# A change to a kernel

A Trainium2 kernel in Tile. Each change is traced through the code before it is run; then its result is given, and at the end why.

## The inputs

From the reference program:

~~~python
kernel_name = 'mk_macaron_d1_jaxref_r4_2dcbd9'
~~~

The reference program's inputs, by name, type and shape:

~~~text
L0_attn_x: float32 [8, 512, 512]
L0_attn_Wq: float32 [512, 1024]
L0_attn_Wk: float32 [512, 256]
L0_attn_Wv: float32 [512, 128]
L0_attn_Wo: float32 [512, 512]
L0_attn_lq1: float32 [16, 32]
L0_attn_lq2: float32 [16, 32]
L0_attn_lk1: float32 [16, 32]
L0_attn_lk2: float32 [16, 32]
L0_attn_rms_w: float32 [32]
L0_ffn_router_w: float32 [512, 16]
L0_ffn_router_b: float32 [16]
L0_ffn_expert_w: float32 [512, 512]
L0_ffn_expert_b: float32 [512]
~~~

## The kernel

This version passes the check below.

~~~python
from contextlib import ExitStack
from types import SimpleNamespace
import concourse.bass as bass
import concourse.tile as tile
from concourse import mybir
from concourse._compat import with_exitstack
from concourse.masks import make_identity
F32 = mybir.dt.float32
I32 = mybir.dt.int32
AF = mybir.ActivationFunctionType
ALU = mybir.AluOpType
AX = mybir.AxisListType
PSUM = bass.MemoryType.PSUM
P = 128
B, S, E = 8, 512, 512
NT = B * S // P
TPB = S // P
EC = E // P
H, KVH, D = 16, 4, 32
R = H // KVH
NEXP = 16
TOPK = B * S // NEXP
LAM_INIT = 0.8 - 0.6 * 1.0
LN_EPS = 1e-5
RMS_EPS = 1e-8
BIG = 1e30
C_COSQ, C_SINQ, C_COSK, C_SINK = 0, S, 2 * S, 3 * S
C_SWAP = 4 * S
C_BLK = C_SWAP + P
C_LOW = C_BLK + P
C_SEG = C_LOW + P
C_ALL = C_SEG + B
@with_exitstack
def macaron_kernel(
    ctx: ExitStack,
    tc: tile.TileContext,
    x: bass.AP,
    wq: bass.AP,
    wk: bass.AP,
    wv: bass.AP,
    wo: bass.AP,
    lq1: bass.AP,
    lq2: bass.AP,
    lk1: bass.AP,
    lk2: bass.AP,
    rms_w: bass.AP,
    router_w: bass.AP,
    router_b: bass.AP,
    expert_w: bass.AP,
    expert_b: bass.AP,
    consts: bass.AP,
    out: bass.AP,
):
    nc = tc.nc
    xt = x.rearrange("b (i p) e -> b p i e", p=P)
    outt = out.rearrange("b (i p) e -> b p i e", p=P)
    keep = ctx.enter_context(tc.tile_pool(name="keep", bufs=1))
    x_sb = [keep.tile([P, TPB, E], F32, name=f"x{b}", tag=f"x{b}") for b in range(B)]
    rb_sb = keep.tile([P, NEXP], F32, name="rb_sb")
    nc.gpsimd.dma_start(rb_sb, router_b.partition_broadcast(P))
    cst = keep.tile([P, 2 * S], F32, name="cst")
    cosk, sink = cst[:, :S], cst[:, S:]
    ident = keep.tile([P, P], F32, name="ident")
    make_identity(nc, ident)
    mpos = keep.tile([P, S], F32, name="mpos")
    nc.gpsimd.memset(mpos, 0.0)
    nc.gpsimd.affine_select(
        out=mpos, in_=mpos, compare_op=ALU.is_ge, fill=BIG, base=S - P, pattern=[[-1, S]],
        channel_multiplier=1,
    )
    hsum = keep.tile([P, 4], F32, name="hsum")
    nc.gpsimd.memset(hsum, 1.0 / D)
    for base, mult in ((0, 1), (D - 1, -1)):
        nc.gpsimd.affine_select(
            out=hsum, in_=hsum, compare_op=ALU.is_ge, fill=0.0, base=base,
            pattern=[[-D * mult, 4]], channel_multiplier=mult,
        )
    ln_eps = keep.tile([P, 1], F32, name="ln_eps")
    nc.gpsimd.memset(ln_eps, LN_EPS)
    sum4 = keep.tile([P, NEXP], F32, name="sum4")
    def pool(name, side):
        stack = ExitStack()
        p = stack.enter_context(tc.tile_pool(name=name, bufs=1, side=side, reuse_waits="tile"))
        return SimpleNamespace(tile=p.tile, close=stack.close)
    banks = ctx.enter_context(tc.tile_pool(name="ps", bufs=1, space=PSUM))
    turns = {}
    def bank(of, name, shape=(P, S)):
        n = turns[of] = turns.get(of, -1) + 1
        return banks.tile(list(shape), F32, name=name, tag=f"b{of[n % len(of)]}")
    MISC = (6, 7)
    PRE_UPDATES = {4: 2, 5: 1, 6: 1, 7: 1, 8: 1, 9: 1, 10: 1, 11: 2, 12: 2, 13: 3, 14: 3, 15: 3, 16: 3, 17: 4}
    PRE_PRODUCTS = {0: 4, 5: 3}
    EARLY = [
        ((0, 0, 1, 1), 1, (2, 2, 3, 3), (3, 3, 4, 4), 5, 6, (5, 6, 7, 8)),
        ((2, 2, 3, 3), 4, (5, 5, 6, 6), (6, 7, 7, 8), 9, 10, (9, 10, 11, 11)),
    ]
    DRAIN = (0, 0, 1, 1, 1, 1, 2, 2, 2, 2, 1, 1, 1)
    ctx.enter_context(tc.manual_schedule())
    tiny = ctx.enter_context(tc.tile_pool(name="tiny", bufs=2))
    wpool = pool("weights", "left")
    wq_sb = wpool.tile([P, EC, 2 * H * D], F32, name="wq_sb")
    wk_sb = wpool.tile([P, EC, 2 * KVH * D], F32, name="wk_sb")
    wv_sb = wpool.tile([P, EC, KVH * D], F32, name="wv_sb")
    wo_sb = keep.tile([P, 2, 2, E], F32, name="wo_sb")
    rms_sb = keep.tile([P, 1], F32, name="rms_sb")
    over = keep.tile([P, 2, 4, R], F32, name="over")
    nc.gpsimd.memset(over, -1.0)
    neglam = over.rearrange("p g (q a) r -> p (g q) a r", a=2)[:, :, 1, :]
    def load_weights():
        nc.sync.dma_start(cst, consts[:, C_COSK:C_SWAP])
        nc.sync.dma_start(wk_sb, wk.rearrange("(c p) n -> p c n", p=P))
        nc.sync.dma_start(wv_sb, wv.rearrange("(c p) n -> p c n", p=P))
        nc.sync.dma_start(wq_sb, wq.rearrange("(c p) n -> p c n", p=P))
        for g in range(KVH):
            nc.sync.dma_start(
                rms_sb[g * D : (g + 1) * D, :], rms_w.rearrange("(d o) -> d o", o=1)
            )
        wo_v = wo.rearrange("(rh rl gp par d) n -> par rh d gp rl n", rh=2, rl=2, gp=2, par=2)
        for par in range(2):
            for rh in range(2):
                p0 = (2 * par + rh) * D
                for gp in range(2):
                    nc.sync.dma_start(wo_sb[p0 : p0 + D, gp], wo_v[par, rh, :, gp])
    lsum = [keep.tile([P, H], F32, name=f"lsum{n}", tag=f"lsum{n}") for n in range(2)]
    lqk = {}
    def lambda_load(n, a, c):
        def do(pool):
            lqk[n] = [pool.tile([P, H, D], F32, name=f"l{m}t{n}", tag=f"l{m}t") for m in "qk"]
            nc.sync.dma_start(lqk[n][0], a.partition_broadcast(P))
            nc.sync.dma_start(lqk[n][1], c.partition_broadcast(P))
        return do
    def lambda_products(n):
        return lambda pool: nc.gpsimd.tensor_mul(lqk[n][0], lqk[n][0], lqk[n][1])
    def lambda_sums(n):
        return lambda pool: nc.vector.tensor_reduce(lsum[n], lqk[n][0], AX.X, ALU.add)
    def lambda_exp(n):
        return lambda pool: nc.scalar.activation(lsum[n], lsum[n], AF.Exp)
    def lambda_end(wp):
        nc.gpsimd.tensor_sub(lsum[1], lsum[1], lsum[0])
        nc.gpsimd.tensor_scalar(
            neglam, lsum[1].rearrange("p (g r) -> p g r", r=R), -LAM_INIT, None, ALU.add
        )
    def scale_wo_rows(wp):
        nc.gpsimd.tensor_scalar(rms_sb, rms_sb, 1.0 - LAM_INIT, None, ALU.mult)
    def scale_wo(q):
        def do(wp):
            nc.gpsimd.tensor_scalar(
                wo_sb[:, q // 2, q % 2], wo_sb[:, q // 2, q % 2], rms_sb, None, ALU.mult
            )
        return do
    prepare = {
        0: [lambda_load(0, lq1, lk1)],
        2: [lambda_products(0)],
        3: [lambda_sums(0), lambda_load(1, lq2, lk2)],
        4: [lambda_exp(0)],
        5: [lambda_products(1), scale_wo_rows],
        6: [lambda_sums(1), scale_wo(0), scale_wo(1)],
        7: [lambda_exp(1), lambda_end, scale_wo(2), scale_wo(3)],
    }
    def ffn(f):
        home, at = {}, {}
        buf, mvs, rstds, nmrs, xns, tps, lgps, lgT, lgs, held = ({} for _ in range(10))
        def new(kind, name, shape, dtype=F32, tag=None, **kw):
            return home[kind].tile(list(shape), dtype, name=f"{name}{f}", tag=tag or kind, **kw)
        def load():
            held["rwp"] = new("we", "rwp", [P, EC, 32], tag="rwp")
            nc.vector.memset(held["rwp"], 0.0)
            nc.sync.dma_start(
                held["rwp"][:, :, :NEXP], router_w.rearrange("(c p) n -> p c n", p=P)
            )
            held["we"] = new("we", "we", [P, EC, E])
            nc.sync.dma_start(held["we"], expert_w.rearrange("(c p) n -> p c n", p=P))
        def load_bias():
            held["eb"] = new("we", "eb", [P, E], tag="eb")
            nc.sync.dma_start(held["eb"], expert_b.partition_broadcast(P))
        def load_choice():
            held["sel"] = new("sel", "sel", [P, C_ALL - C_BLK])
            nc.sync.dma_start(held["sel"], consts[:, C_BLK:])
        def stats_tile(b, i):
            if i == 0:
                mvs[b] = tiny.tile([P, TPB, 2], F32, name=f"mv{f}_{b}", tag="mv")
            s6 = tiny.tile([P, 6], F32, name=f"s6{f}_{b}_{i}", tag="s6")
            nc.vector.bn_stats(s6, x_sb[b][:, i, :])
            nc.vector.bn_aggr(mvs[b][:, i, :], s6)
        def stats_root(b):
            rstds[b] = tiny.tile([P, TPB], F32, name=f"rstd{f}_{b}", tag="rstd", bufs=3)
            nc.scalar.activation(rstds[b], mvs[b][:, :, 1], AF.Ln, bias=ln_eps)
            nc.scalar.activation(rstds[b], rstds[b], AF.Exp, scale=-0.5)
        def stats_shift(b):
            nmrs[b] = tiny.tile([P, TPB], F32, name=f"nmr{f}_{b}", tag="nmr", bufs=3)
            nc.vector.scalar_tensor_tensor(
                nmrs[b], mvs[b][:, :, 0], -1.0, rstds[b], ALU.mult, ALU.mult
            )
        def stats(b):
            for i in range(TPB):
                stats_tile(b, i)
            stats_root(b)
            stats_shift(b)
        def normalise(b, tiles=range(TPB), engine=nc.gpsimd):
            first = None
            for i in tiles:
                xns[b, i] = new("xn", f"xn{b}_{i}_", [P, E], bufs=4)
                ins = engine.tensor_scalar(
                    xns[b, i], x_sb[b][:, i, :], rstds[b][:, i : i + 1], nmrs[b][:, i : i + 1],
                    ALU.mult, ALU.add,
                )
                first = first or ins
            return first
        def turn_pe(b, i):
            tps[b, i] = bank(at["tp"], f"tp{f}_{b}_{i}")
            xn = xns.pop((b, i))
            for c in range(EC):
                nc.tensor.transpose(
                    tps[b, i][:, c * P : (c + 1) * P], xn[:, c * P : (c + 1) * P], ident
                )
        def turn_put(b, i):
            if b not in buf:
                buf[b] = new(f"y{b}", f"y{b}_", [P, TPB, E])
            nc.scalar.copy(buf[b][:, i, :], tps.pop((b, i)))
        def turn(b, tiles):
            for i in tiles:
                turn_pe(b, i)
                turn_put(b, i)
        def logits_pe(b):
            lgps[b] = bank(at["lgp"], f"lgp{f}_{b}")
            xT = buf[b].rearrange("p i (c t) -> p c i t", c=EC)
            for c in range(EC):
                nc.tensor.matmul(
                    lgps[b][32 * c : 32 * (c + 1), :], held["rwp"][:, c, :], xT[:, c], start=True,
                    stop=True, tile_position=(0, 32 * c),
                )
        def logits_put(b):
            lgT[b] = new("lgT", f"lgT{b}_", [P, S], bufs=2)
            nc.scalar.copy(lgT[b], lgps.pop(b))
        def sums_pe(b):
            lgs[b] = bank(at["lg"], f"lg{f}_{b}", [P, TPB, NEXP])
            for i in range(TPB):
                nc.tensor.matmul(
                    lgs[b][:, i, :], lgT[b][:, i * P : (i + 1) * P], sum4, start=True, stop=True
                )
        def sums_put(b):
            if "l" not in held:
                held["l"] = new("l", "l", [P, B, TPB, NEXP])
            nc.vector.tensor_tensor(
                held["l"][:, b], lgs.pop(b), rb_sb.unsqueeze(1).to_broadcast([P, TPB, NEXP]),
                ALU.add,
            )
        products = [(b, i, c) for b in range(B) for i in range(TPB) for c in range(EC)]
        def product():
            b, i, c = products.pop(0)
            if c == 0:
                held["yps"] = bank(at["y"], f"yps{f}_{b}_{i}")
            nc.tensor.matmul(
                held["yps"], buf[b][:, i, c * P : (c + 1) * P], held["we"][:, c, :],
                start=(c == 0), stop=(c == EC - 1),
            )
            return (b, i, held["yps"]) if c == EC - 1 else None
        def product_put(b, i, yps):
            nc.scalar.copy(buf[b][:, i, :], yps)
        def product_bias(b, i):
            return nc.gpsimd.tensor_tensor(buf[b][:, i, :], buf[b][:, i, :], held["eb"], ALU.add)
        def expert(count):
            for _ in range(count):
                done = product() if products else None
                if done:
                    product_put(*done)
                    product_bias(*done[:2])
        def softmax(h):
            if h == 0:
                held["mx"] = new("mx", "mx", [P, B, TPB])
                held["pr"] = new("pr", "pr", [P, TPB, B, NEXP])
            s = slice(4 * h, 4 * h + 4)
            l, m = held["l"][:, s], held["mx"][:, s]
            l3 = l.rearrange("p b i n -> p (b i) n")
            m2 = m.rearrange("p b i -> p (b i)")
            ml = m2.unsqueeze(2).to_broadcast([P, 16, NEXP])
            nc.vector.tensor_reduce(m2, l3, AX.X, ALU.max)
            nc.vector.tensor_tensor(l3, l3, ml, ALU.subtract)
            nc.scalar.activation(l3, l3, AF.Exp)
            nc.vector.tensor_reduce(m2, l3, AX.X, ALU.add)
            nc.vector.reciprocal(m2, m2)
            nc.vector.tensor_tensor(
                held["pr"][:, :, s].rearrange("p i b n -> p b i n"), l,
                m.unsqueeze(3).to_broadcast([P, 4, TPB, NEXP]), ALU.mult,
            )
        def arrive(b, soon=-1):
            def first():
                turn(b, (0, 1))
                if b > 0:
                    expert(2)
            def second():
                turn(b, (2, 3))
                ahead = 2 if b > soon else 1
                if b + ahead < B:
                    stats(b + ahead)
                if b + 1 < B:
                    normalise(b + 1)
                if b > 0:
                    expert(1)
            def third():
                logits_pe(b)
                logits_put(b)
                expert(1 if b > 0 else 4)
                sums_pe(b)
                sums_put(b)
                if b == soon:
                    stats(b + 2)
                if b == 5:
                    softmax(0)
            return first, second, third
        def search(per_bit, behind):
            blk, low = held["sel"][:, :P], held["sel"][:, P : 2 * P]
            seg = held["sel"][:, C_SEG - C_BLK : C_SEG - C_BLK + B]
            softmax(1)
            expert(6)
            tp = bank(at["tp"], f"tps{f}", [P, TPB, P])
            for i in range(TPB):
                nc.tensor.transpose(
                    tp[:, i, :], held["pr"][:, i].rearrange("p b n -> p (b n)"), ident
                )
            expert(2)
            st = new("st", "sT", [P, S])
            nc.vector.tensor_copy(st, tp.rearrange("p i t -> p (i t)"))
            thr = tiny.tile([P, 1], I32, name=f"thr{f}", tag="thr", bufs=1)
            nc.vector.memset(thr, 0)
            gt = new("gt", "gt", [P, S])
            for bit in range(29, -1, -1):
                cand = tiny.tile([P, 1], I32, name=f"cand{f}_{bit}", tag="cand")
                nc.vector.tensor_scalar(cand, thr, 1 << bit, None, ALU.bitwise_or)
                cnt = tiny.tile([P, 1], F32, name=f"cnt{f}_{bit}", tag="cnt")
                nc.vector.tensor_scalar(
                    gt, st, cand.bitcast(F32), None, ALU.is_ge, ALU.add, accum_out=cnt
                )
                tot = bank(at["tot"], f"tot{f}_{bit}", [P, 1])
                nc.tensor.matmul(tot, blk, cnt, start=True, stop=True)
                expert(per_bit[bit % len(per_bit)])
                ge = tiny.tile([P, 1], I32, name=f"ge{f}_{bit}", tag="ge")
                nc.vector.tensor_scalar(ge, tot, TOPK - 0.5, None, ALU.is_ge)
                nc.vector.scalar_tensor_tensor(
                    thr, ge, bit, thr, ALU.logical_shift_left, ALU.bitwise_or
                )
            tf = thr.bitcast(F32)
            cg = tiny.tile([P, 1], F32, name=f"cg{f}", tag="cg", bufs=1)
            ce = tiny.tile([P, 1], F32, name=f"ce{f}", tag="ce", bufs=1)
            eq = new("eq", "eq", [P, S])
            nc.vector.tensor_scalar(eq, st, tf, None, ALU.is_equal, ALU.add, accum_out=ce)
            nc.vector.tensor_scalar(gt, st, tf, None, ALU.is_gt, ALU.add, accum_out=cg)
            expert(behind[0])
            tot = bank(at["tot"], f"tote{f}", [P, 1])
            nc.tensor.matmul(tot, low, ce, start=True, stop=False)
            nc.tensor.matmul(tot, blk, cg, start=False, stop=True)
            expert(behind[1])
            rank = new("rank", "rank", [P, S])
            nc.vector.tensor_tensor_scan(rank, eq, eq, 0.0, ALU.add, ALU.max)
            nc.vector.tensor_tensor(rank, rank, eq, ALU.mult)
            nc.vector.scalar_tensor_tensor(gt, st, tf, st, ALU.is_ge, ALU.mult)
            need = tiny.tile([P, 1], F32, name=f"need{f}", tag="need", bufs=1)
            nc.vector.tensor_scalar(need, tot, -1.0, float(TOPK), ALU.mult, ALU.add)
            nc.vector.tensor_scalar(need, need, 0.0, None, ALU.max)
            nc.vector.scalar_tensor_tensor(gt, rank, need, gt, ALU.is_le, ALU.mult)
            cps = bank(at["tot"], f"cps{f}", [P, TPB, B])
            for i in range(TPB):
                nc.tensor.matmul(
                    cps[:, i, :], gt[:, i * P : (i + 1) * P], seg, start=True, stop=True
                )
            held["wt"] = tiny.tile([P, TPB, B], F32, name=f"wt{f}", tag="wt", bufs=1)
            nc.vector.tensor_scalar(held["wt"], cps, 0.5, None, ALU.mult)
        def update(b, i):
            nc.vector.scalar_tensor_tensor(
                x_sb[b][:, i, :], buf[b][:, i, :], held["wt"][:, i, b : b + 1],
                x_sb[b][:, i, :], ALU.mult, ALU.add,
            )
        return SimpleNamespace(**{n: v for n, v in locals().items() if n != "f"})
    def attention(f0, f1, home, first_end, projections_end, drain):
        QSCALE = -1.0 / float(D) ** 0.5
        def misc(name):
            return bank(MISC, name)
        def norm_steps(at, b, st):
            mv = tiny.tile([P, TPB, 2], F32, name=f"mv{b}", tag="a_mv", bufs=1)
            rstd = tiny.tile([P, TPB], F32, name=f"rstd{b}", tag="a_rstd", bufs=1)
            nmr = tiny.tile([P, TPB], F32, name=f"nmr{b}", tag="a_nmr", bufs=1)
            hs, ps = {}, {}
            def stats(i):
                s6 = tiny.tile([P, 6], F32, name=f"s6_{b}_{i}", tag="a_s6")
                nc.vector.bn_stats(s6, x_sb[b][:, i, :])
                nc.vector.bn_aggr(mv[:, i, :], s6)
            def scale():
                nc.scalar.activation(rstd, mv[:, :, 1], AF.Ln, bias=ln_eps)
                nc.scalar.activation(rstd, rstd, AF.Exp, scale=-0.5)
            def shift():
                nc.vector.scalar_tensor_tensor(
                    nmr, mv[:, :, 0], -1.0, rstd, ALU.mult, ALU.mult
                )
            def apply(i):
                where, tag = home["h"]
                hs[i] = where.tile([P, E], F32, name=f"h{b}_{i}", tag=tag, bufs=2)
                return nc.gpsimd.tensor_scalar(
                    hs[i], x_sb[b][:, i, :], rstd[:, i : i + 1], nmr[:, i : i + 1],
                    ALU.mult, ALU.add,
                )
            def turn(i):
                ps[i] = misc(f"htp{b}_{i}")
                for c in range(EC):
                    nc.tensor.transpose(
                        ps[i][:, c * P : (c + 1) * P], hs[i][:, c * P : (c + 1) * P], ident
                    )
            def put(i):
                if i == 0:
                    st["hT"] = home["hT"].tile([P, EC, S], F32, name=f"hT{b}", tag="hT")
                nc.scalar.copy(
                    st["hT"][:, :, i * P : (i + 1) * P],
                    ps[i].rearrange("p (c t) -> p c t", c=EC),
                )
            for i in range(TPB):
                at((0, 0, 3, 3)[i], "dve", lambda i=i: stats(i))
                at((6, 7, 8, 9)[i], "pool", lambda i=i: apply(i))
                at((7, 8, 10, 10)[i], "short", lambda i=i: turn(i))
                at((7, 8, 10, 10)[i], "act mid", lambda i=i: put(i))
            at(4, "act", scale)
            at(5, "mid", shift)
        def value_steps(at, o, b, st):
            t = {}
            def pe(h):
                if h == 0:
                    t["ps"] = misc(f"vps{b}")
                for i in (2 * h, 2 * h + 1):
                    for c in range(EC):
                        nc.tensor.matmul(
                            t["ps"][:, i * P : (i + 1) * P],
                            st["hT"][:, c, i * P : (i + 1) * P], wv_sb[:, c, :],
                            start=(c == 0), stop=(c == EC - 1),
                        )
            def act():
                st["v"] = home["v"].tile([P, TPB, KVH * D], F32, name=f"v{b}", tag="v", bufs=2)
                nc.scalar.copy(st["v"].rearrange("p i d -> p (i d)"), t["ps"])
            at(o, "long", lambda: (pe(0), pe(1)))
            at(o + 1, "act mid", act)
        def rope_steps(at, o, b, gp, n, st):
            name = f"r{b}_{gp}_{n}"
            c0 = gp * P if n == 0 else (gp * R + n - 1) * P
            w = wk_sb if n == 0 else wq_sb
            t = {}
            def pe(h):
                if h == 0:
                    t["ps"] = misc(f"{name}_ps")
                for c in (2 * h, 2 * h + 1):
                    nc.tensor.matmul(
                        t["ps"], w[:, c, c0 : c0 + P], st["hT"][:, c, :],
                        start=(c == 0), stop=(c == EC - 1),
                    )
            def dve():
                f = 1.0 if n == 0 else QSCALE
                out = home[f"kq{gp}"].tile([P, S], F32, name=name, tag=f"kq{gp}_{n}")
                st["kq"][gp][n] = out
                nc.vector.scalar_tensor_tensor(out, t["ps"], f, cosk, ALU.mult, ALU.mult)
                by = home["by"].tile([P, S], F32, name=f"{name}_by", tag="by", bufs=2)
                nc.vector.scalar_tensor_tensor(by, t["ps"], -f, sink, ALU.mult, ALU.mult)
                t["sw"] = home["sw"].tile([P, S], F32, name=f"{name}_sw", tag="sw", bufs=2)
                to = t["sw"].rearrange("(h two) t -> two h t", two=2)
                of = by.rearrange("(h two) t -> two h t", two=2)
                for two in range(2):
                    nc.sync.dma_start(to[two], of[1 - two])
            def pool():
                out = st["kq"][gp][n]
                return nc.gpsimd.tensor_add(out, out, t["sw"])
            at(o, "long", lambda: (pe(0), pe(1)))
            at(o + 1, "mid", dve)
            at(o + 2, "pool", pool)
        def finish_steps(at, os, b, i, st):
            name = f"f{b}_{i}"
            t = {}
            def square():
                t["sq"] = home["sq"].tile([P, 4, P], F32, name=f"{name}_sq", tag="sq", bufs=2)
                t["u"] = tiny.tile([P, H], F32, name=f"{name}_u", tag="u")
                z2 = st["z2"][:, i * H : (i + 1) * H]
                nc.scalar.activation(t["sq"], st["aT"][i], AF.Square)
                nc.scalar.activation(t["u"], z2, AF.Square, scale=RMS_EPS**0.5)
            def sums():
                t["ss"] = misc(f"{name}_ss")
                for c in range(4):
                    nc.tensor.matmul(
                        t["ss"][:, c * 4 : (c + 1) * 4], t["sq"][:, c, :], hsum,
                        start=True, stop=True,
                    )
            def add_eps():
                nc.vector.tensor_tensor(t["u"], t["u"], t["ss"][:, :H], ALU.add)
            def root():
                nc.scalar.activation(t["u"], t["u"], AF.Ln)
                nc.scalar.activation(t["u"], t["u"], AF.Exp, scale=-0.5)
            def turn():
                t["f"] = misc(f"{name}_f")
                for c in range(4):
                    for q in range(4):
                        nc.tensor.matmul(
                            t["f"][q * D : (q + 1) * D, c * P : (c + 1) * P],
                            t["u"][:, 4 * c + q : 4 * c + q + 1].to_broadcast([P, D]), ident,
                            start=True, stop=True, tile_position=(0, q * D),
                        )
            def norm():
                t["an"] = home["sq"].tile([P, 4, P], F32, name=f"{name}_an", tag="sq", bufs=2)
                nc.vector.tensor_tensor(
                    t["an"], st["aT"][i], t["f"].rearrange("p (c q) -> p c q", c=4), ALU.mult
                )
            def pe(h):
                if h == 0:
                    t["o"] = misc(f"{name}_o")
                for c in (2 * h, 2 * h + 1):
                    nc.tensor.matmul(
                        t["o"], t["an"][:, c, :], wo_sb[:, c // 2, c % 2, :],
                        start=(c == 0), stop=(c == 3),
                    )
            def residual():
                nc.vector.tensor_add(x_sb[b][:, i, :], x_sb[b][:, i, :], t["o"])
            o0, o1, o2, o3, o4 = os
            at(o0, "act", square)
            at(o1, "short", sums)
            at(o1, "dve", add_eps)
            at(o1, "act", root)
            at(o3, "short", turn)
            at(o3, "dve", norm)
            at(o4, "long", lambda: (pe(0), pe(1)))
            at(o4 + 1, "mid", residual)
        def scores(u):
            i, n = u["i"], u["n"]
            kq = u["st"]["kq"][u["gp"]]
            u["sc"] = [
                bank((j,), f"sc{u['id']}_{j}")
                for j in range(4)
            ]
            for r, head in enumerate(u["heads"]):
                for j in range(4):
                    nc.tensor.matmul(
                        u["sc"][j][:, r * n : (r + 1) * n],
                        kq[1 + head][j * D : (j + 1) * D, i * P : (i + 1) * P],
                        kq[0][j * D : (j + 1) * D, :n], start=True, stop=True,
                    )
        def energies(u, js):
            n, nr = u["n"], u["nr"]
            if js[0] == 0:
                u["e"] = home["e"].tile([P, 4, S], F32, name=f"e{u['id']}", tag="e", bufs=2)
                u["nb"] = tiny.tile([P, 4 * R], F32, name=f"nb{u['id']}", tag="nb", bufs=4)
                u["z"] = tiny.tile([P, 2, 4 * R], F32, name=f"z{u['id']}", tag="z", bufs=4)
            for j in js:
                for r in range(nr):
                    c = j * nr + r
                    nc.vector.tensor_tensor_reduce(
                        out=u["e"][:, j, r * n : (r + 1) * n],
                        in0=u["sc"][j][:, r * n : (r + 1) * n], in1=mpos[:, S - n :],
                        scale=1.0, scalar=3e38, op0=ALU.add, op1=ALU.min,
                        accum_out=u["nb"][:, c : c + 1],
                    )
        def exps(u):
            n, nr = u["n"], u["nr"]
            for j in range(4):
                for r in range(nr):
                    c = j * nr + r
                    e = u["e"][:, j, r * n : (r + 1) * n]
                    nc.scalar.activation(
                        e, e, AF.Exp, bias=u["nb"][:, c : c + 1], scale=-1.0,
                        accum_out=u["z"][:, 0, c : c + 1],
                    )
        def factors(u):
            nr, h = u["nr"], u["heads"]
            z1 = u["z"][:, 1, : 4 * nr]
            nc.vector.reciprocal(z1, u["z"][:, 0, : 4 * nr])
            z1 = z1.rearrange("p (j r) -> p j r", j=4)
            nc.vector.tensor_tensor(
                z1, z1, over[:, u["gp"], :, h[0] : h[-1] + 1 : 2 if nr == 2 else 1], ALU.mult
            )
        def weigh(u):
            n, nr = u["n"], u["nr"]
            if nr == R:
                z = u["z"][:, :, : 4 * nr].rearrange("p k (q a r) -> p k q a r", q=2, a=2)
                fac = tiny.tile([P, 2, R], F32, name=f"fac{u['id']}", tag="fac")
                nc.gpsimd.tensor_tensor(fac, z[:, 1, :, 1, :], z[:, 0, :, 0, :], ALU.mult)
                for par in range(2):
                    e = u["e"][:, 2 * par + 1, :].rearrange("p (r n) -> p r n", r=nr)
                    nc.gpsimd.tensor_tensor(
                        e, e, fac[:, par, :].unsqueeze(2).to_broadcast([P, R, n]), ALU.mult
                    )
            else:
                for par in range(2):
                    j = 2 * par + 1
                    for r in range(nr):
                        c = j * nr + r
                        e = u["e"][:, j, r * n : (r + 1) * n]
                        nc.gpsimd.tensor_scalar(
                            e, e, u["z"][:, 1, c : c + 1], u["z"][:, 0, c - nr : c - nr + 1],
                            ALU.mult, ALU.mult,
                        )
            ed = u["e"].rearrange("p (q a) s -> p q a s", a=2)[:, :, 1, : nr * n]
            ed = ed.rearrange("p q (r n) -> p q r n", r=nr)[:, :, :, n - P :]
            for e in (ed[:, :, 0],) if nr == 1 else (ed[:, 0], ed[:, 1]):
                nc.gpsimd.affine_select(
                    out=e, in_=e, compare_op=ALU.is_ge, fill=-BIG, base=0,
                    pattern=[[0, max(nr, 2)], [-1, P]], channel_multiplier=1,
                )
        def difference(u):
            n, nr = u["n"], u["nr"]
            u["t"] = home["t"].tile([P, 2, S], F32, name=f"t{u['id']}", tag="t", bufs=3)
            u["nm"] = tiny.tile([P, 2, R], F32, name=f"nm{u['id']}", tag="nm", bufs=4)
            for par in range(2):
                for r in range(nr):
                    s = slice(r * n, (r + 1) * n)
                    u["diff"] = nc.vector.tensor_tensor_reduce(
                        out=u["t"][:, par, s], in0=u["e"][:, 2 * par, s],
                        in1=u["e"][:, 2 * par + 1, s],
                        scale=u["z"][:, 1, 2 * par * nr + r : 2 * par * nr + r + 1], scalar=3e38,
                        op0=ALU.add, op1=ALU.min, accum_out=u["nm"][:, par, r : r + 1],
                    )
        def exps2(u):
            n, nr, gp, i = u["n"], u["nr"], u["gp"], u["i"]
            z2 = u["st"]["z2"]
            for par in range(2):
                for r, rr in enumerate(u["heads"]):
                    col = i * H + (gp * 2 + rr % 2) * 4 + par * 2 + rr // 2
                    t = u["t"][:, par, r * n : (r + 1) * n]
                    nc.scalar.activation(
                        t, t, AF.Exp, bias=u["nm"][:, par, r : r + 1], scale=-1.0,
                        accum_out=z2[:, col : col + 1],
                    )
        def turn_pe(u):
            n, nr, i = u["n"], u["nr"], u["i"]
            if u["first"]:
                u["unit"]["eT"] = home["eT"].tile(
                    [P, 2, i + 1, u["width"], P], F32, name=f"eT{u['id']}", tag="eT",
                    bufs=2,
                )
            u["tp"] = [
                bank((4 + par,), f"tp{u['id']}_{par}")
                for par in range(2)
            ]
            for par in range(2):
                for c in range(i + 1):
                    for r in range(nr):
                        o = (c * nr + r) * P
                        nc.tensor.transpose(
                            u["tp"][par][:, o : o + P],
                            u["t"][:, par, r * n + c * P : r * n + (c + 1) * P], ident,
                        )
        def turn_copy(u, par):
            nr, i = u["nr"], u["i"]
            w0 = 0 if u["first"] else nr
            o = u["unit"]["eT"][:, par, :, w0 : w0 + nr, :]
            s = u["tp"][par][:, : (i + 1) * nr * P].rearrange(
                "p (c r t) -> p c r t", c=i + 1, r=nr
            )
            if par == 0:
                nc.vector.tensor_copy(o, s)
            else:
                nc.scalar.copy(o, s)
        def values_pe(u):
            i, gp, w = u["i"], u["gp"], u["width"] // 2
            eT, v = u["unit"]["eT"], u["st"]["v"]
            av = misc(f"av{u['id']}")
            u["av"] = av
            for c in range(i + 1):
                for par in range(2):
                    g = 2 * gp + par
                    for rh in range(2):
                        p0 = (2 * par + rh) * D
                        nc.tensor.matmul(
                            av[p0 : p0 + D, : w * P], v[:, c, g * D : (g + 1) * D],
                            eT[:, par, c, w * rh : w * (rh + 1), :].rearrange(
                                "p r t -> p (r t)"
                            ),
                            start=(c == 0), stop=(c == i), tile_position=(0, p0),
                        )
        def values_out(u):
            gp, i, w = u["gp"], u["i"], u["width"] // 2
            c0 = 2 * gp + u["heads"][0] % 2
            if c0 == 0:
                u["st"]["aT"][i] = home["aT"].tile(
                    [P, 4, P], F32, name=f"aT{u['id']}", tag=f"aT{i}"
                )
            nc.vector.tensor_copy(
                u["st"]["aT"][i][:, c0 : c0 + w, :].rearrange("p r t -> p (r t)"),
                u["av"][:, : w * P],
            )
        slots = {}
        def placer(k0):
            return lambda o, slot, fn: slots.setdefault((k0 + o, slot), []).append(fn)
        def fill(k, slot, after=None):
            for fn in slots.pop((k, slot), ()):
                first = fn()
                if after is not None:
                    tc.add_manual_dep(
                        first.ins, after.ins.name,
                        mybir.DependencyInfo(
                            mybir.DependencyClass.Sync, mybir.DependencyReason.DATA
                        ),
                        reason="order",
                    )
        def new_batch():
            return dict(kq=[{}, {}], aT={})
        blocks = []
        starts = []
        for b in range(B):
            for gp in range(2):
                starts.append(len(blocks))
                for i in range(TPB):
                    for unit in (
                        [[(0, 1, 2, 3)]], [[(0, 2)], [(1, 3)]], [[(0,), (2,)], [(1,), (3,)]],
                    )[min(i, 2)]:
                        info = {}
                        for heads in unit:
                            blocks.append(dict(
                                id=f"{b}_{gp}_{i}_{heads[0]}", b=b, gp=gp, i=i,
                                n=(i + 1) * P, nr=len(heads), heads=heads, unit=info,
                                width=len(heads) * len(unit), first=heads is unit[0],
                                last=heads is unit[-1],
                            ))
        K = len(blocks)
        starts.append(K)
        sts = {}
        def plan(ph):
            b, gp = divmod(ph, 2)
            at = placer(starts[ph])
            if gp == 0:
                if b < B:
                    for n, o in enumerate((0, 0, 1, 2, 3)):
                        rope_steps(at, o, b, 1, n, sts[b])
                    if b + 1 < B:
                        sts[b + 1] = new_batch()
                        norm_steps(at, b + 1, sts[b + 1])
                if b > 0:
                    finish_steps(at, (0, 1, 1, 4, 5), b - 1, 2, sts[b - 1])
                    finish_steps(at, (3, 5, 6, 7, 8), b - 1, 3, sts[b - 1])
            else:
                if b + 1 < B:
                    for n, o in enumerate((0, 0, 1, 2, 4)):
                        rope_steps(at, o, b + 1, 0, n, sts[b + 1])
                    value_steps(at, 2, b + 1, sts[b + 1])
                finish_steps(at, (4, 5, 5, 7, 9), b, 0, sts[b])
                finish_steps(at, (6, 7, 8, 9, 10), b, 1, sts[b])
                if b == B - 1:
                    for n, os in enumerate(EARLY):
                        early_steps(at, n, *os)
        def early_steps(at, b, o_stats, o_root, o_norm, o_turn, o_logits, o_sums, o_prod):
            done = {}
            for i in range(TPB):
                at(o_stats[i], "dve", lambda i=i: f1.stats_tile(b, i))
                at(o_norm[i], "pool", lambda i=i: f1.normalise(b, (i,)))
                at(o_turn[i], "short", lambda i=i: f1.turn_pe(b, i))
                at(o_turn[i], "act mid", lambda i=i: f1.turn_put(b, i))
                def products(i=i):
                    done[i] = [f1.product() for c in range(EC)][-1]
                at(o_prod[i], "long", products)
                at(o_prod[i] + 1, "act mid", lambda i=i: f1.product_put(*done[i]))
                at(o_prod[i] + 1, "pool", lambda i=i: f1.product_bias(b, i))
            at(o_root, "act", lambda: f1.stats_root(b))
            at(o_root + 1, "mid", lambda: f1.stats_shift(b))
            at(o_logits, "short", lambda: f1.logits_pe(b))
            at(o_logits, "act mid", lambda: f1.logits_put(b))
            at(o_sums, "short", lambda: f1.sums_pe(b))
            at(o_sums, "dve", lambda: f1.sums_put(b))
        sts[0] = new_batch()
        order = ("short", "long", "act mid", "mid", "dve", "act", "pool")
        pre = placer(-20)
        norm_steps(pre, 0, sts[0])
        for n in range(R + 1):
            rope_steps(pre, 12 + n, 0, 0, n, sts[0])
        updates = [(b, i) for b in range(1, B) for i in range(TPB)]
        def update_some(count):
            for _ in range(min(count, len(updates))):
                f0.update(*updates.pop(0))
        for o, count in PRE_UPDATES.items():
            pre(o, "dve", lambda count=count: update_some(count))
        for o, count in PRE_PRODUCTS.items():
            pre(o, "short", lambda count=count: f0.expert(count))
        for k in range(-20, -2):
            for slot in order:
                fill(k, slot)
        assert not updates and not f0.products
        first_end()
        value_steps(placer(-2), 0, 0, sts[0])
        for k in (-2, -1):
            for slot in order:
                fill(k, slot)
        for k in range(K + 13):
            u = blocks[k] if k < K else None
            u1, uE, u2, u3 = (blocks[k - d] if 0 <= k - d < K else None for d in (1, 2, 3, 4))
            if k in starts:
                ph = starts.index(k)
                if ph == 2 * B - 1:
                    projections_end()
                plan(ph)
                if ph < 2 * B and ph % 2 == 0:
                    sts[ph // 2]["z2"] = tiny.tile(
                        [P, TPB * H], F32, name=f"z2_{ph // 2}", tag="z2"
                    )
            if u is not None:
                u["st"] = sts[u["b"]]
            if k == 0:
                scores(u)
            if u2 is not None:
                turn_pe(u2)
            if u3 is not None and u3["last"]:
                values_pe(u3)
            fill(k, "short")
            if u1 is not None:
                factors(u1)
                weigh(u1)
            if u is not None:
                energies(u, (0,))
            if u is not None:
                energies(u, (1, 2, 3))
            if k + 1 < K:
                blocks[k + 1]["st"] = sts[blocks[k + 1]["b"]]
                scores(blocks[k + 1])
            if uE is not None:
                exps2(uE)
            if u is not None:
                exps(u)
            fill(k, "act mid")
            fill(k, "mid")
            if u2 is not None:
                turn_copy(u2, 0)
            if u2 is not None:
                turn_copy(u2, 1)
            fill(k, "long")
            if u3 is not None and u3["last"]:
                values_out(u3)
            fill(k, "dve")
            if u1 is not None:
                difference(u1)
            fill(k, "act")
            fill(k, "pool", after=u1 and u1["diff"])
            if k >= K:
                drain(k - K)
        assert not slots, list(slots)
    f0, f1 = ffn(0), ffn(1)
    Y = [f"y{b}" for b in range(B)]
    SMALL = ("xn", "lgT", "l", "mx", "pr")
    CHOICE = ("st", "gt", "eq", "rank", "sel")
    first_y, first_b, first_s = (
        pool("first_y", "right"), pool("first_b", "right"), pool("first_s", "left")
    )
    f0.home.update(dict.fromkeys([*Y[1:], "we"], first_y), y0=first_b)
    f0.home.update(dict.fromkeys(SMALL + CHOICE, first_s))
    f0.at.update(tp=(0, 1), y=(2, 3, 4), lgp=(5,), lg=(6,), tot=(7,))
    nc.scalar.preload_act_table_set("natural_log_exp_and_others")
    for i in range(TPB):
        nc.sync.dma_start(x_sb[0][:, i, :], xt[0][:, i, :])
    f0.load()
    for b in range(1, B):
        nc.sync.dma_start(x_sb[b], xt[b])
        if b == 2:
            f0.load_bias()
    f0.load_choice()
    load_weights()
    nc.gpsimd.tensor_copy(sum4, ident[:, :NEXP])
    for j in range(1, 4):
        nc.gpsimd.tensor_tensor(sum4, sum4, ident[:, 32 * j : 32 * j + NEXP], ALU.add)
    f0.stats(0)
    f0.normalise(0, (0, 1), nc.vector)
    f0.normalise(0, (2, 3))
    for b in range(B):
        for part in f0.arrive(b, soon=1):
            part()
        for fn in prepare.get(b, ()):
            fn(first_s)
    f0.search((2, 3), (2, 4))
    for i in range(TPB):
        f0.update(0, i)
    first_s.close()
    first_b.close()
    proj = pool("proj", "left")
    home = dict(
        hT=proj, kq0=proj, by=proj, sw=proj, h=(proj, "sw")
    )
    opened = {}
    def first_end():
        first_y.close()
        opened["out"], opened["blocks"] = pool("out", "right"), pool("blocks", "right")
        home.update(aT=opened["out"], sq=opened["out"], h=(opened["out"], "sq"))
        home.update(dict.fromkeys(("kq1", "v", "e", "t", "eT"), opened["blocks"]))
    def projections_end():
        proj.close()
        wpool.close()
        opened["early"] = pool("early", "left")
        f1.home.update(dict.fromkeys([*Y[:3], "we", *SMALL], opened["early"]))
        f1.at.update(tp=MISC, y=MISC, lgp=MISC, lg=MISC)
        f1.load()
        f1.load_bias()
    def blocks_end():
        opened["blocks"].close()
        opened["late"] = pool("late", "right")
        f1.home.update(dict.fromkeys([*Y[3:], *CHOICE], opened["late"]))
        f1.load_choice()
    rest = [part for b in range(len(EARLY), B) for part in f1.arrive(b)]
    def drain(k):
        if k == 0:
            f1.at.update(tp=(0, 1), y=(2, 3))
        b = len(EARLY) + k
        if k < 2:
            for i in range(TPB):
                f1.stats_tile(b, i)
        if 0 < k < 3:
            f1.stats_root(b - 1)
            f1.stats_shift(b - 1)
        if k == 1:
            f1.normalise(b - 1)
        if k == 4:
            blocks_end()
            f1.at.update(lgp=(4,), lg=(5,))
        for _ in range(DRAIN[k]):
            rest.pop(0)()
    attention(f0, f1, home, first_end, projections_end, drain)
    f1.at.update(y=(2, 3, 6), tot=(7,))
    for part in rest:
        part()
    f1.search((2,), (0, 2))
    f1.expert(len(f1.products))
    for b in range(B):
        part = 1 if b in (0, B - 1) else 2
        for i in range(TPB):
            f1.update(b, i)
            if i % part == part - 1:
                tiles = slice(i + 1 - part, i + 1)
                (nc.sync if i % (2 * part) < part else nc.scalar).dma_start(
                    outt[b][:, tiles, :], x_sb[b][:, tiles, :]
                )
    for name in ("late", "out", "early"):
        opened[name].close()
_OUT = ((B, S, E), "float32")
def _constants():
    import numpy as np
    c = np.zeros((P, C_ALL), np.float32)
    p = np.arange(P)
    theta = (1.0 / np.float32(10000.0) ** (np.arange(0, 2 * D, 2, dtype=np.float32) / np.float32(2 * D))).astype(np.float32)
    ang = np.arange(S, dtype=np.float32)[None, :] * theta[(p % (2 * D)) // 2][:, None]
    cos, sin = np.cos(ang), np.sin(ang)
    sin = np.where(p % 2 == 0, -1.0, 1.0)[:, None].astype(np.float32) * sin
    neg = np.float32(-1.0 / np.sqrt(D))
    c[:, C_COSQ : C_COSQ + S], c[:, C_SINQ : C_SINQ + S] = neg * cos, neg * sin
    c[:, C_COSK : C_COSK + S], c[:, C_SINK : C_SINK + S] = cos, sin
    c[p, C_SWAP + (p ^ 1)] = 1.0
    same = p[:, None] % NEXP == p[None, :] % NEXP
    c[:, C_BLK : C_BLK + P] = same
    c[:, C_LOW : C_LOW + P] = same & (p[:, None] // NEXP < p[None, :] // NEXP)
    c[p, C_SEG + p // NEXP] = 1.0
    return c
def kernel(**inputs):
    import numpy as np
    import concourse.bacc as bacc
    from concourse.bass_utils import run_bass_kernel_spmd
    a = {n: np.asarray(v) for n, v in inputs.items()}
    wq = a["L0_attn_Wq"].reshape(E, 2, 2, R, 2 * D).transpose(0, 1, 3, 2, 4).reshape(E, 2 * H * D)
    wo = a["L0_attn_Wo"].reshape(KVH, R, D, E).transpose(1, 0, 2, 3).reshape(E, E)
    arrays = {
        "x": a["L0_attn_x"],
        "wq": wq,
        "wk": a["L0_attn_Wk"],
        "wv": a["L0_attn_Wv"],
        "wo": wo,
        "lq1": a["L0_attn_lq1"],
        "lq2": a["L0_attn_lq2"],
        "lk1": a["L0_attn_lk1"],
        "lk2": a["L0_attn_lk2"],
        "rms_w": a["L0_attn_rms_w"],
        "router_w": a["L0_ffn_router_w"],
        "router_b": a["L0_ffn_router_b"],
        "expert_w": a["L0_ffn_expert_w"],
        "expert_b": a["L0_ffn_expert_b"],
        "consts": _constants(),
    }
    arrays = {f"in_{n}_dram": np.ascontiguousarray(v) for n, v in arrays.items()}
    nc = bacc.Bacc("TRN2", target_bir_lowering=False, num_devices=1)
    args = [
        nc.dram_tensor(n, v.shape, mybir.dt.from_np(v.dtype), kind="ExternalInput").ap()
        for n, v in arrays.items()
    ]
    args.append(
        nc.dram_tensor("out_dram", _OUT[0], mybir.dt.from_np(np.dtype(_OUT[1])), kind="ExternalOutput").ap()
    )
    with tile.TileContext(nc) as tc:
        macaron_kernel(tc, *args)
    r = run_bass_kernel_spmd(nc, [arrays], core_ids=[0])
    return r.results[0]["out_dram"]
~~~

## The check

Each version is built for the chip and then run in the instruction-level simulator with its race detector on. The run must end, and the outputs must be finite and agree with the reference within bounds. A version can fail by a data race, a semaphore race, a deadlock, NaN or inf, wrong values, a read of memory that it has not written, or a refusal by the build. The simulator fills memory that was never written with NaN and refuses most reads of bytes that still belong to an earlier tile. Tile gives a tile its slot at its first write; tiles of one tag take their slots in the order in which the code first writes them, while other ready work may be reordered; a deadlock over slots is found when the kernel is built. The race detector takes semaphore waits and drains, with what follows from them, as order. Queue order serves between TensorE's matmuls and transposes, except in the row-tile case below; on another engine it does not order a compute instruction's write after an earlier compute instruction's read, whatever the distance. It also counts as data races, when nothing orders them, two engines on one PSUM bank and 32-partition quadrant, reads included; two matmuls from different row tiles of one tiling mode into one bank and quadrant; and two Pool instructions in which different Q7 cores both read or both write the same 16 partitions, the cores being counted from each operand's start partition. A wait on an engine's compute instruction covers its earlier compute instructions. Most reads of SBUF or PSUM bytes last written under another tensor's name are refused, padding included.

## Change 1, to the kernel above

~~~diff
--- before.py
+++ after.py
@@ -68,13 +68,17 @@
         out=mpos, in_=mpos, compare_op=ALU.is_ge, fill=BIG, base=S - P, pattern=[[-1, S]],
         channel_multiplier=1,
     )
-    hsum = keep.tile([P, 4], F32, name="hsum")
+    hsum = keep.tile([P, 32], F32, name="hsum")
     nc.gpsimd.memset(hsum, 1.0 / D)
     for base, mult in ((0, 1), (D - 1, -1)):
         nc.gpsimd.affine_select(
             out=hsum, in_=hsum, compare_op=ALU.is_ge, fill=0.0, base=base,
-            pattern=[[-D * mult, 4]], channel_multiplier=mult,
+            pattern=[[-D * mult, 32]], channel_multiplier=mult,
         )
+    idle = keep.tile([P, 1], F32, name="idle")
+    nc.vector.tensor_reduce(
+        idle, ident.rearrange("p (c k) -> p c k", c=4)[:, :, 4:], AX.XY, ALU.add
+    )
     ln_eps = keep.tile([P, 1], F32, name="ln_eps")
     nc.gpsimd.memset(ln_eps, LN_EPS)
     sum4 = keep.tile([P, NEXP], F32, name="sum4")
@@ -319,11 +323,11 @@
                     tp[:, i, :], held["pr"][:, i].rearrange("p b n -> p (b n)"), ident
                 )
             expert(2)
-            st = new("st", "sT", [P, S])
+            st = new("xn", "sT", [P, S], bufs=4)
             nc.vector.tensor_copy(st, tp.rearrange("p i t -> p (i t)"))
             thr = tiny.tile([P, 1], I32, name=f"thr{f}", tag="thr", bufs=1)
             nc.vector.memset(thr, 0)
-            gt = new("gt", "gt", [P, S])
+            gt = new("xn", "gt", [P, S], bufs=4)
             for bit in range(29, -1, -1):
                 cand = tiny.tile([P, 1], I32, name=f"cand{f}_{bit}", tag="cand")
                 nc.vector.tensor_scalar(cand, thr, 1 << bit, None, ALU.bitwise_or)
@@ -342,7 +346,7 @@
             tf = thr.bitcast(F32)
             cg = tiny.tile([P, 1], F32, name=f"cg{f}", tag="cg", bufs=1)
             ce = tiny.tile([P, 1], F32, name=f"ce{f}", tag="ce", bufs=1)
-            eq = new("eq", "eq", [P, S])
+            eq = new("xn", "eq", [P, S], bufs=4)
             nc.vector.tensor_scalar(eq, st, tf, None, ALU.is_equal, ALU.add, accum_out=ce)
             nc.vector.tensor_scalar(gt, st, tf, None, ALU.is_gt, ALU.add, accum_out=cg)
             expert(behind[0])
@@ -350,7 +354,7 @@
             nc.tensor.matmul(tot, low, ce, start=True, stop=False)
             nc.tensor.matmul(tot, blk, cg, start=False, stop=True)
             expert(behind[1])
-            rank = new("rank", "rank", [P, S])
+            rank = new("xn", "rank", [P, S], bufs=4)
             nc.vector.tensor_tensor_scan(rank, eq, eq, 0.0, ALU.add, ALU.max)
             nc.vector.tensor_tensor(rank, rank, eq, ALU.mult)
             nc.vector.scalar_tensor_tensor(gt, st, tf, st, ALU.is_ge, ALU.mult)
@@ -434,7 +438,7 @@
                 st["v"] = home["v"].tile([P, TPB, KVH * D], F32, name=f"v{b}", tag="v", bufs=2)
                 nc.scalar.copy(st["v"].rearrange("p i d -> p (i d)"), t["ps"])
             at(o, "long", lambda: (pe(0), pe(1)))
-            at(o + 1, "act mid", act)
+            at(o + 1, "act first", act)
         def rope_steps(at, o, b, gp, n, st):
             name = f"r{b}_{gp}_{n}"
             c0 = gp * P if n == 0 else (gp * R + n - 1) * P
@@ -479,21 +483,25 @@
                 t["ss"] = misc(f"{name}_ss")
                 for c in range(4):
                     nc.tensor.matmul(
-                        t["ss"][:, c * 4 : (c + 1) * 4], t["sq"][:, c, :], hsum,
-                        start=True, stop=True,
-                    )
-            def add_eps():
-                nc.vector.tensor_tensor(t["u"], t["u"], t["ss"][:, :H], ALU.add)
+                        t["ss"][32 * c : 32 * (c + 1), :P], hsum, t["sq"][:, c, :],
+                        start=True, stop=False, tile_position=(0, 32 * c),
+                    )
+                for c in range(4):
+                    nc.tensor.matmul(
+                        t["ss"][32 * c : 32 * c + 4, :P], t["u"][:, 4 * c : 4 * c + 4], ident,
+                        start=False, stop=True, tile_position=(0, 32 * c),
+                    )
             def root():
-                nc.scalar.activation(t["u"], t["u"], AF.Ln)
-                nc.scalar.activation(t["u"], t["u"], AF.Exp, scale=-0.5)
+                r = t["r"] = tiny.tile([P, P], F32, name=f"{name}_r", tag="r")
+                nc.scalar.activation(r, t["ss"][:, :P], AF.Ln, bias=idle)
+                nc.scalar.activation(r, r, AF.Exp, scale=-0.5)
             def turn():
                 t["f"] = misc(f"{name}_f")
                 for c in range(4):
                     for q in range(4):
                         nc.tensor.matmul(
                             t["f"][q * D : (q + 1) * D, c * P : (c + 1) * P],
-                            t["u"][:, 4 * c + q : 4 * c + q + 1].to_broadcast([P, D]), ident,
+                            ident[:, 32 * c + q : 32 * c + q + 1].to_broadcast([P, D]), t["r"],
                             start=True, stop=True, tile_position=(0, q * D),
                         )
             def norm():
@@ -514,8 +522,7 @@
             o0, o1, o2, o3, o4 = os
             at(o0, "act", square)
             at(o1, "short", sums)
-            at(o1, "dve", add_eps)
-            at(o1, "act", root)
+            at(o1, "act mid", root)
             at(o3, "short", turn)
             at(o3, "dve", norm)
             at(o4, "long", lambda: (pe(0), pe(1)))
@@ -564,7 +571,7 @@
             z1 = u["z"][:, 1, : 4 * nr]
             nc.vector.reciprocal(z1, u["z"][:, 0, : 4 * nr])
             z1 = z1.rearrange("p (j r) -> p j r", j=4)
-            nc.vector.tensor_tensor(
+            nc.gpsimd.tensor_tensor(
                 z1, z1, over[:, u["gp"], :, h[0] : h[-1] + 1 : 2 if nr == 2 else 1], ALU.mult
             )
         def weigh(u):
@@ -681,6 +688,8 @@
         def placer(k0):
             return lambda o, slot, fn: slots.setdefault((k0 + o, slot), []).append(fn)
         def fill(k, slot, after=None):
+            if slot == "act mid":
+                fill(k, "act first")
             for fn in slots.pop((k, slot), ()):
                 first = fn()
                 if after is not None:
@@ -746,7 +755,7 @@
                 def products(i=i):
                     done[i] = [f1.product() for c in range(EC)][-1]
                 at(o_prod[i], "long", products)
-                at(o_prod[i] + 1, "act mid", lambda i=i: f1.product_put(*done[i]))
+                at(o_prod[i] + 1, "act first", lambda i=i: f1.product_put(*done[i]))
                 at(o_prod[i] + 1, "pool", lambda i=i: f1.product_bias(b, i))
             at(o_root, "act", lambda: f1.stats_root(b))
             at(o_root + 1, "mid", lambda: f1.stats_shift(b))
@@ -832,7 +841,7 @@
     f0, f1 = ffn(0), ffn(1)
     Y = [f"y{b}" for b in range(B)]
     SMALL = ("xn", "lgT", "l", "mx", "pr")
-    CHOICE = ("st", "gt", "eq", "rank", "sel")
+    CHOICE = ("sel",)
     first_y, first_b, first_s = (
         pool("first_y", "right"), pool("first_b", "right"), pool("first_s", "left")
     )
~~~

### Trace

1. The hunks, in order.
- `hsum` grows from [P, 4] to [P, 32], with the selects widened to match. A new `idle` [P, 1] is a DVE reduce over `ident`.
- `st`, `gt`, `eq`, `rank` move to tag `xn` with 4 slots. `CHOICE` keeps only `sel`.
- The v copy and the early `product_put` move to a new slot, "act first", which `fill` runs before "act mid".
- `sums` writes a transposed `ss` [128, :P] in a MISC bank by eight column-tiled matmuls. `add_eps` is gone.
- `root` writes a new tiny tile `r` [P, P], from slot "act mid". `turn` reads `r` with one-hot columns of `ident`.
- The multiply in `factors` moves from DVE to Pool.

2. `hsum` values. The first select keeps p - 32j >= 0 and the second keeps 31 - p + 32j >= 0. For j = 0..3, column j is 1/32 on partitions 32j..32j+31. For j = 4 the first test is p - 128 < 0 everywhere, so columns 4..31 are zero. All 32 columns are written by the memset.

3. `idle` values. `ident` viewed as [P, 4, 32] and cut to `[:, :, 4:]` sums to 1 where p % 32 >= 4 and to 0 elsewhere. `ident` is written by `make_identity` before the read. DVE may reduce along the free dimensions.

4. `sums`. The first matmul for c has K = 128, M = 32, N = 128, and its output is partitions 32c..32c+31. Row q < 4 gets the mean square of head 4c+q per token, and rows q >= 4 get 0. The second has `t["u"][:, 4c:4c+4]` stationary and `ident` moving, so row 32c+q gets u[token, 4c+q]. The old sum had column 4c+q for the same head, so the layouts agree.
Does start=True of one quadrant spoil another? The Trainium skill's PSUM page says `first_mm` clears the bank only in the quadrants written, and the four outputs lie in four quadrants. The second set is issued after all four first ones with start=False. It finds its bits set in its own quadrant and adds on rows 32c..32c+3. All eight have row tile 0 with 128 rows, so no two row tiles share the bank.
No stop=True matmul writes rows 32c+4..32c+31. By the same page `last_mm` has no observable effect, and those rows hold a written 0. Whether the simulator insists on a stop there is not shown.

5. `root`. Ln(ss + idle) reads all 128 partitions, every one written by the M = 32 matmuls. Idle rows give Ln(1) = 0 and Exp gives 1, which is finite. Rows q < 4 have bias 0 and a positive sum. Could 0 times a log of zero give NaN in `turn`? No row takes Ln(0), since the unused rows carry bias 1. The [P, 1] bias is legal for ScalarE, which also reads PSUM.

6. `turn`. The stationary operand is column 32c+q of `ident` repeated 32 times, and the moving one is `r`. Every output row is r[32c+q, token]. The old form gave u[token, 4c+q]. These are equal, and the output positions are unchanged.

7. Order of one finish. `os` = (0,1,1,4,5): `square` at 0 "act", `sums` at 1 "short", `root` at 1 "act mid" later in the same step, `turn` at 4. (3,5,6,7,8), (4,5,5,7,9) and (6,7,8,9,10) keep the same order. `r` has two slots: in a gp = 1 phase it is written at 5 and at 7 and read at 7 and at 9, so two are enough. `u` is now last read at o1.

8. Can MISC banks and ACT order form a cycle? `ss` at step k may take the bank that `vps` took in "long" of k-1. Its reader, the v copy, is in "act first", ahead of `root` on ACT. Early `yps` likewise has its reader in "act first". Rope and `o` readers are on DVE in "mid". They wait for "long" matmuls of the step before, and none waits for a later ACT instruction.
The crowded step is offset 7 of phase 15: av(A), f(B), ss(A), then two `tps` on B and A. `ss` waits for `values_out` on DVE. Ahead of it are the reciprocal in `factors(u1)`, which needs only `exps` of the step before, `energies(u)`, whose scores were issued a step earlier, and `turn_copy(u2, 0)`, whose transposes come earlier on PE. None of them needs an ACT instruction behind `root`. The first `tps` waits for `norm` of f on DVE, whose `an` takes the slot of a `sq` last read at offset 5. The second waits for `root`, which ACT has ahead of both puts. The product in "long" then waits for a put. No cycle closes.

9. Drain boundary. The products at offset 11 (twice) take both banks in step K, and their puts run in "act first" of K+1. `ss` of finish (7, 2) is in "short" of K+1 and its `root` in "act mid", so the puts are ahead. `fill(k, "act mid")` always empties "act first", in the pre loop too (vps at -2, copy at -1), so `assert not slots` holds.

10. `xn` slots. Do four search tiles fit beside live `xn` tiles? `turn_pe` pops and reads every `xn` before `search`, since all of `arrive` has run. Then st, gt, eq, rank take exactly four slots of 2048 bytes, with no fifth request. Each is fully written before its first read: `st` by the copy, `gt` and `eq` by tensor_scalar outputs, `rank` by the scan. `first_s` and `early` are still open at their searches.

11. `factors` on Pool. All operands are SBUF, 4 x nr elements from partition 0. The reciprocal on DVE comes before, `weigh` on Pool and `difference` on DVE after. Tile places these waits, Pool after Pool included. Each Q7 core keeps to its own partitions. `over` is complete after `lambda_end`. The reciprocal needs only `exps` of the step before, so Pool cannot block itself.

12. Space with `early`, `out` and `blocks` open, in bytes per partition. keep: 65536 for x, 8192 wo, 4096 cst, 2048 mpos, 512 ident, 128 hsum and about 480 for the rest, 80992. early: 24576 + 8192 + 512 + 2048 + 8192 + 4096 + 2048 + 128 + 2048 = 51840. out: 12288. blocks: 10240 + 4096 + 16384 + 12288 + 16384 = 59392. Sum 204512. tiny, with `r` at 1024, is about 3700. The total is about 208200 against about 208 KiB, so it fits. The first phase loses 8 KiB by the shared tag.

13. Weighing. No fault is met. The riskiest new access is the ACT read of `t["ss"][:, :P]`. It is closed for data by the M = 32 start=True matmuls that write every row, and for progress by `fill(k, "act first")` ahead of `root`. What remains is a possible objection to a group stopped on only 4 of its 32 rows, which the chip's rules do not support. The forecast is a pass.

Verdict before the run: it passes the check (chance of passing: 83 in 100).

### Result

The version passed the check.

## Why change 1 passed

A near version deadlocked:

~~~text
DeadlockException: Deadlock detected!
Tile tp1_1_2_14279 (needed by I-14280, InstMatmult from kernel.py::222) is waiting for a slot of tag 'b7' of pool 'ps' (bufs=1); all of that tag's slots are held by f7_1_ss_14265.
If the tiles on a line above must be live at the same time, raise bufs= for their tag or give some of them another tag.
  line 987, in kernel: with tile.TileContext(nc) as tc:
~~~

From that version to this one (the hunks that bear on the fault; 3 others are left out):

~~~diff
--- before.py
+++ after.py
@@ -444,5 +439,5 @@
                 nc.scalar.copy(st["v"].rearrange("p i d -> p (i d)"), t["ps"])
             at(o, "long", lambda: (pe(0), pe(1)))
-            at(o + 1, "act mid", act)
+            at(o + 1, "act first", act)
         def rope_steps(at, o, b, gp, n, st):
             name = f"r{b}_{gp}_{n}"
@@ -526,5 +523,5 @@
             at(o0, "act", square)
             at(o1, "short", sums)
-            at(o1, "act", root)
+            at(o1, "act mid", root)
             at(o3, "short", turn)
             at(o3, "dve", norm)
@@ -692,4 +689,6 @@
             return lambda o, slot, fn: slots.setdefault((k0 + o, slot), []).append(fn)
         def fill(k, slot, after=None):
+            if slot == "act mid":
+                fill(k, "act first")
             for fn in slots.pop((k, slot), ()):
                 first = fn()
@@ -757,5 +756,5 @@
                     done[i] = [f1.product() for c in range(EC)][-1]
                 at(o_prod[i], "long", products)
-                at(o_prod[i] + 1, "act mid", lambda i=i: f1.product_put(*done[i]))
+                at(o_prod[i] + 1, "act first", lambda i=i: f1.product_put(*done[i]))
                 at(o_prod[i] + 1, "pool", lambda i=i: f1.product_bias(b, i))
             at(o_root, "act", lambda: f1.stats_root(b))
~~~

The tightest place is offset 7 of the last phase. "short" there issues `f7_0_f`, `f7_1_ss`, `tp1_1_1` and `tp1_1_2` over two MISC banks, so `ss` and the last `tps` share one, which the message names as `b7`.

In the near version `root`, the only reader of `ss`, stood at `at(o1, "act", root)`. `turn_put` of `tp1_1_2` stood ahead of it in "act mid". The transpose waits for `root` to free b7, `root` stands behind `turn_put` on ScalarE, and `turn_put` waits for the transpose. The message names the waiting tile and its holder; the ScalarE leg follows from the code, where `tc.manual_schedule()` makes ScalarE issue its instructions in the order written.

`at(o1, "act mid", root)` breaks the cycle. `plan` registers `finish_steps` before `early_steps`, so `root` comes ahead of the puts.

That move alone would likely close another cycle (not run). `ss` takes the bank of the product issued in "long" of offset 6, whose `product_put` is registered after `root`. `fill(k, "act first")` puts it ahead; the `v` copy gets the same guard.

The deciding rule, from the code: the release of a one-slot bank must not stand on ScalarE behind an instruction that needs the bank's next tile.

On a chip. No chip run of this version is shown, and a pass in the simulator leaves that open.

The trace in hindsight. The forecast was right. Step 8 decided it, with the ACT order of `root`, the puts and "act first".

Step 8 is false in "av(A)" and "`ss` waits for `values_out` on DVE". At offset 7 `u3` is block 3 of the phase, the first half of a two-block unit, so its `last` is false and no `values_pe` runs. The bank of `ss` was held by the product of offset 6, read by `product_put` in "act first". Step 8's general words on early `yps` still cover it. Its case of `ss` taking the bank of `vps` from "long" of k-1 does not arise: `vps` is issued at offset 2 of a gp = 1 phase (or at step -2), and no `sums` stands in the step after it.

Step 12's "about 3700" for tiny is an estimate without a sum; the build accepted the space. The result also settles step 4's doubt about rows without a stop, for the simulator only.

To carry over. When a PSUM tile's reader moves to an in-order engine that also empties other tiles of the same one-slot banks, list the tiles of each bank in issue order and check that no release on that engine stands behind an instruction that needs the bank's next tile.
